# A change to a kernel

A Trainium2 kernel in raw Bass. Each change is traced through the code before it is run; then its result is given, and at the end why.

## The inputs

The reference program's inputs, by name, type and shape:

~~~text
dense_ctx: float32 [512, 16]
ids: int32 [512, 39]
tbl_0: float32 [1000, 16]
tbl_1: float32 [12500, 16]
tbl_2: float32 [1000, 16]
tbl_3: float32 [12500, 16]
tbl_4: float32 [12500, 16]
tbl_5: float32 [12500, 16]
tbl_6: float32 [125000, 16]
tbl_7: float32 [1250, 16]
tbl_8: float32 [125000, 16]
tbl_9: float32 [12500, 16]
tbl_10: float32 [1250, 16]
tbl_11: float32 [12500, 16]
tbl_12: float32 [125000, 16]
tbl_13: float32 [12500, 16]
tbl_14: float32 [1000, 16]
tbl_15: float32 [125000, 16]
tbl_16: float32 [125000, 16]
tbl_17: float32 [1000, 16]
tbl_18: float32 [1250, 16]
tbl_19: float32 [1250, 16]
tbl_20: float32 [125000, 16]
tbl_21: float32 [1000, 16]
tbl_22: float32 [125000, 16]
tbl_23: float32 [12500, 16]
tbl_24: float32 [125000, 16]
tbl_25: float32 [12500, 16]
tbl_26: float32 [1250, 16]
tbl_27: float32 [12500, 16]
tbl_28: float32 [12500, 16]
tbl_29: float32 [1000, 16]
tbl_30: float32 [1000, 16]
tbl_31: float32 [12500, 16]
tbl_32: float32 [125000, 16]
tbl_33: float32 [1000, 16]
tbl_34: float32 [1000, 16]
tbl_35: float32 [12500, 16]
tbl_36: float32 [1250, 16]
tbl_37: float32 [12500, 16]
tbl_38: float32 [125000, 16]
W_top1: float32 [272, 512]
b_top1: float32 [512]
W_top2: float32 [512, 256]
b_top2: float32 [256]
W_top3: float32 [256, 1]
L0_rec_W0: float32 [1521, 128]
L0_rec_W1: float32 [4992, 128]
~~~

## The kernel

This version passes the check below.

~~~python
from contextlib import ExitStack
import concourse.bass as bass
from concourse import mybir
F32 = mybir.dt.float32
F32R = mybir.dt.float32r
BF16 = mybir.dt.bfloat16
I32 = mybir.dt.int32
ALU = mybir.AluOpType
ACT = mybir.ActivationFunctionType
P = 128
B, NF, D, O = 512, 39, 16, 128
CTX, H1, H2 = 16, 512, 256
TILE = 128
TILES = B // TILE
ROTS = NF // 2 + 1
RPT = P // NF
KT = -(-ROTS // RPT)
KROWS = [NF * min(RPT, ROTS - RPT * k) for k in range(KT)]
R = NF * RPT
COLS = 512
GROUPS = TILE * D // COLS
GB = COLS // D
BB = P // D
SUB = GB // BB
MX = NF + 1
PRING = 4
AHEAD = 3
SELS = KT + 1
GS = TILES * GROUPS
M1, M2 = H1 // P, H2 // P
def posted(q):
    return q - 1 if q and q != GROUPS else None
def early(q):
    return q % GROUPS == GROUPS - 1 and GROUPS < q < GS - 1
def turns():
    out = [("parts", 0, 0), ("parts", 0, 1)]
    for q in range(GS):
        if posted(q) is not None:
            out.append(("e", q - 1, 0))
        if early(q):
            out += [("parts", (q + 1) // GROUPS, half) for half in range(2)]
        if posted(q) is not None:
            out += [("z", q - 1, j) for j in range(SUB)]
        if q == GROUPS - 1 or q == GS - 1:
            out += [("e", q, 0)] + [("z", q, j) for j in range(SUB)]
        if q == GROUPS - 1:
            out += [("parts", 1, 0), ("parts", 1, 1)]
    return out
def ahead(q):
    return GROUPS if q < GROUPS else GS
def cin_tower(nc, A, out):
    ctx = ExitStack()
    with ctx:
        def sb(name, shape, dt=F32):
            return ctx.enter_context(nc.sbuf_tensor(name, shape, dt))
        def sem(name):
            return ctx.enter_context(nc.semaphore(name))
        ident = sb("ident", [P, P])
        ident16 = sb("ident16", [P, P], BF16)
        sel = sb("sel", [R, SELS, R], BF16)
        sel_m = sb("sel_m", [R, NF], BF16)
        own = sb("own", [P, BB])
        w0 = sb("w0", [R, KT, O])
        w0_hi = sb("w0_hi", [R, KT, O], F32R)
        w0_lo = sb("w0_lo", [R, KT, O], F32R)
        w0_mirror = sb("w0_mirror", [R, KT, O])
        w1 = sb("w1", [P, NF, O])
        wt1 = sb("wt1", [P, 2, H1])
        wt1_ctx = sb("wt1_ctx", [CTX, H1])
        wt2 = sb("wt2", [P, M1, H2])
        wt3 = sb("wt3", [P, M2])
        b1 = sb("b1", [P, M1])
        b2 = sb("b2", [P, M2])
        ctx_t = sb("ctx_t", [CTX, B])
        ids = sb("ids", [P, TILES, NF], I32)
        emb = sb("emb", [P, TILES, NF * D])
        rest = sb("rest", [P, D, NF])
        parts = sb("parts", [P, D, R], BF16)
        parts_t = [sb(f"parts_t{p}", [R, TILE, D], BF16) for p in range(2)]
        z_sb = [sb(f"z_sb{p}", [P, MX, TILE]) for p in range(2)]
        r2_sb = sb("r2_sb", [P, TILE])
        h1_sb = sb("h1_sb", [P, M1, TILE])
        h2_sb = sb("h2_sb", [P, M2, TILE])
        y_sb = sb("y_sb", [1, B])
        left = [sb(f"left{p}", [R, COLS]) for p in range(2)]
        pairs = [sb(f"pairs{p}", [R, COLS]) for p in range(PRING)]
        pairs_hi = [sb(f"pairs_hi{p}", [R, COLS], F32R) for p in range(PRING)]
        pairs_lo = [sb(f"pairs_lo{p}", [R, COLS], F32R) for p in range(PRING)]
        x1t_sb = sb("x1t_sb", [P, COLS])
        x1_sb = sb("x1_sb", [P, SUB, O])
        diag = [sb(f"diag{p}", [P, SUB, BB, MX]) for p in range(2)]
        bank = [ctx.enter_context(nc.psum_tensor(f"bank{n}", [P, 512], F32)) for n in range(8)]
        ps_sel = bank[0:AHEAD]
        ps_x = bank[3:5]
        ps_mlp = bank[5]
        ps_turn = bank[6:8]
        turn_order = turns()
        def turn_bank(*entry):
            return ps_turn[turn_order.index(entry) % 2]
        s_ids = sem("s_ids")
        s_const = sem("s_const")
        s_w0 = sem("s_w0")
        s_w1 = sem("s_w1")
        s_wt = sem("s_wt")
        s_w0_sum = sem("s_w0_sum")
        s_w0_hi = sem("s_w0_hi")
        s_w0_parts = sem("s_w0_parts")
        s_ones = sem("s_ones")
        s_gather = [sem(f"s_gather{t}") for t in range(TILES)]
        s_hi = sem("s_hi")
        s_rest = sem("s_rest")
        s_mid = sem("s_mid")
        s_parts = sem("s_parts")
        s_pt = sem("s_pt")
        s_parts_t0 = sem("s_parts_t0")
        s_parts_t1 = sem("s_parts_t1")
        s_sel = sem("s_sel")
        s_left = sem("s_left")
        s_pairs = sem("s_pairs")
        s_pairs_hi = sem("s_pairs_hi")
        s_pairs_lo = sem("s_pairs_lo")
        s_l1 = sem("s_l1")
        s_x1t = sem("s_x1t")
        s_xt = sem("s_xt")
        s_x1 = sem("s_x1")
        s_m = sem("s_m")
        s_diag = sem("s_diag")
        s_z = sem("s_z")
        s_z_sb = sem("s_z_sb")
        s_r2 = sem("s_r2")
        s_r2_sb = sem("s_r2_sb")
        s_h1 = sem("s_h1")
        s_h1_sb = sem("s_h1_sb")
        s_h2 = sem("s_h2")
        s_h2_sb = sem("s_h2_sb")
        s_y = sem("s_y")
        s_y_sb = sem("s_y_sb")
        s_out = sem("s_out")
        block = ctx.enter_context(nc.Block())
        @block.sync
        def _(sp):
            sp.dma_start(ids[:, :, :], A["ids"].rearrange("(t p) f -> p t f", p=P)).then_inc(s_ids, 16)
            sp.dma_start(ident16[:, :], A["ident16"].bitcast(BF16)).then_inc(s_const, 16)
            sp.dma_start(ident[:, :], A["ident"]).then_inc(s_const, 16)
            sp.dma_start(sel[:, :, :], A["sel"].bitcast(BF16)).then_inc(s_const, 16)
            sp.dma_start(sel_m[:, :], A["sel_m"].bitcast(BF16)).then_inc(s_const, 16)
            sp.dma_start(own[:, :], A["own"]).then_inc(s_const, 16)
            sp.dma_start(w0[:, :, :], A["w0"]).then_inc(s_w0, 16)
            sp.dma_start(w0_mirror[:, :, :], A["w0_mirror"]).then_inc(s_w0, 16)
            sp.dma_start(w1[:, :, :], A["w1"]).then_inc(s_w1, 16)
            sp.dma_start(wt1[:, :, :], A["wt1"]).then_inc(s_wt, 16)
            sp.dma_start(wt1_ctx[:, :], A["wt1_ctx"]).then_inc(s_wt, 16)
            sp.dma_start(wt2[:, :, :], A["wt2"]).then_inc(s_wt, 16)
            sp.dma_start(wt3[:, :], A["wt3"]).then_inc(s_wt, 16)
            sp.dma_start(b1[:, :], A["b1"]).then_inc(s_wt, 16)
            sp.dma_start(b2[:, :], A["b2"]).then_inc(s_wt, 16)
            sp.dma_start(ctx_t[:, :], A["ctx_t"]).then_inc(s_wt, 16)
            sp.wait_ge(s_y_sb, TILES)
            sp.dma_start(out.rearrange("b o -> o b"), y_sb[:, :]).then_inc(s_out, 16)
            sp.wait_ge(s_out, 16)
        @block.gpsimd
        def _(pool):
            pool.wait_ge(s_ids, 16)
            for t in range(TILES):
                for f in range(NF):
                    nc.gpsimd.indirect_dma_start(
                        out=emb[:, t, f * D:(f + 1) * D], out_offset=None, in_=A[f"tbl_{f}"],
                        in_offset=bass.IndirectOffsetOnAxis(ap=ids[:, t, f:f + 1], axis=0),
                    ).then_inc(s_gather[t], 16)
        @block.scalar
        def _(act):
            def split_hi(t):
                act.wait_ge(s_gather[t], 16 * NF)
                if t:
                    act.wait_ge(s_pt, 2 * t)
                nc.scalar.copy(parts[:, :, 0:NF], emb[:, t, :].rearrange("b (m d) -> b d m", d=D)).then_inc(s_hi, 1)
            def split_mid(t):
                act.wait_ge(s_rest, t + 1)
                nc.scalar.copy(parts[:, :, NF:2 * NF], rest[:, :, :]).then_inc(s_mid, 1)
            def take_parts_t1(t):
                act.wait_ge(s_pt, 2 * t + 2)
                ps = turn_bank("parts", t, 1)[0:R, :].bitcast(BF16)
                nc.scalar.copy(parts_t[t % 2][:, :, D // 2:D].rearrange("r b d -> r d b"),
                               ps.rearrange("r (d b) -> r d b", b=TILE)).then_inc(s_parts_t1, 1)
            def take_left(q):
                act.wait_ge(s_sel, q * SELS + 1)
                if q >= 2:
                    act.wait_ge(s_pairs, (q - 1) * KT)
                nc.scalar.copy(left[q % 2][:, :], ps_sel[q * SELS % AHEAD][0:R, :]).then_inc(s_left, 1)
            def pair_hi(n):
                r = KROWS[n % KT]
                act.wait_ge(s_pairs, n + 1)
                if n >= PRING:
                    act.wait_ge(s_l1, n - PRING + 1)
                nc.scalar.copy(pairs_hi[n % PRING][0:r, :], pairs[n % PRING][0:r, :]).then_inc(s_pairs_hi, 1)
            def take_x1t(q):
                act.wait_ge(s_l1, (q + 1) * KT)
                nc.scalar.copy(x1t_sb[:, :], ps_x[q % 2][:, :]).then_inc(s_x1t, 1)
            def take_x1(q):
                act.wait_ge(s_xt, q + 1)
                nc.scalar.copy(x1_sb[:, :, :], ps_x[q % 2][:, :].rearrange("p (j o) -> p j o", j=SUB)).then_inc(s_x1, 1)
            def take_z(q, j):
                act.wait_ge(s_z, q * SUB + j + 1)
                t, g = divmod(q, GROUPS)
                b0 = g * GB + j * BB
                nc.scalar.copy(z_sb[t % 2][:, :, b0:b0 + BB].rearrange("n m b -> n b m"),
                               turn_bank("z", q, j)[:, 0:BB * MX].rearrange("n (b m) -> n b m", m=MX)).then_inc(s_z_sb, 1)
            def take_r2(t):
                act.wait_ge(s_r2, t + 1)
                nc.scalar.copy(r2_sb[:, :], ps_mlp[:, 0:TILE]).then_inc(s_r2_sb, 1)
            def take_h1(t):
                act.wait_ge(s_h1, t + 1)
                for m in range(M1):
                    last = nc.scalar.activation(h1_sb[:, m, :], ps_mlp[:, m * TILE:(m + 1) * TILE], ACT.Relu,
                                                bias=b1[:, m:m + 1])
                last.then_inc(s_h1_sb, 1)
            def take_h2(t):
                act.wait_ge(s_h2, t + 1)
                for m in range(M2):
                    last = nc.scalar.activation(h2_sb[:, m, :], ps_mlp[:, m * TILE:(m + 1) * TILE], ACT.Relu,
                                                bias=b2[:, m:m + 1])
                last.then_inc(s_h2_sb, 1)
            def take_y(t):
                act.wait_ge(s_y, t + 1)
                nc.scalar.copy(y_sb[:, t * TILE:(t + 1) * TILE], ps_mlp[0:1, 0:TILE]).then_inc(s_y_sb, 1)
            act.wait_ge(s_wt, 16 * 7)
            split_hi(0)
            split_mid(0)
            take_parts_t1(0)
            take_left(0)
            hi = 0
            for q in range(GS):
                for k in range(KT):
                    while hi < min(q * KT + k + AHEAD, ahead(q) * KT):
                        pair_hi(hi)
                        hi += 1
                    if posted(q) is not None:
                        if k == 0:
                            take_x1t(q - 1)
                        if k == 1:
                            take_x1(q - 1)
                        if k >= KT - SUB:
                            take_z(q - 1, k - (KT - SUB))
                    if early(q):
                        t = (q + 1) // GROUPS
                        if k == 0:
                            split_hi(t)
                        if k == 1:
                            split_mid(t)
                        if k == 3:
                            take_parts_t1(t)
                    if k == KT - AHEAD and q + 1 < ahead(q):
                        take_left(q + 1)
                    if q == GROUPS and k == 1:
                        take_h1(0)
                    if q == GROUPS and k == 4:
                        take_h2(0)
                    if q == GROUPS + 1 and k == 0:
                        take_y(0)
                    t, g = q // GROUPS - 1, q % GROUPS
                    if t >= 1:
                        if g == 2 and k == 6:
                            take_r2(t)
                        if g == 3 and k == 1:
                            take_h1(t)
                        if g == 3 and k == 4:
                            take_h2(t)
                        if g == 3 and k == 6:
                            take_y(t)
                if q in (GROUPS - 1, GS - 1):
                    take_x1t(q)
                    take_x1(q)
                    for j in range(SUB):
                        take_z(q, j)
                if q == GROUPS - 1:
                    split_hi(1)
                    split_mid(1)
                    take_r2(0)
                    take_parts_t1(1)
                    take_left(q + 1)
            take_r2(TILES - 1)
            take_h1(TILES - 1)
            take_h2(TILES - 1)
            take_y(TILES - 1)
        @block.vector
        def _(dve):
            def split_rest(t):
                dve.wait_ge(s_hi, t + 1)
                nc.vector.tensor_tensor(rest[:, :, :], emb[:, t, :].rearrange("b (m d) -> b d m", d=D),
                                        parts[:, :, 0:NF], ALU.subtract).then_inc(s_rest, 1)
            def split_lo(t):
                dve.wait_ge(s_mid, t + 1)
                dve.wait_ge(s_rest, t + 1)
                nc.vector.tensor_tensor(parts[:, :, 2 * NF:3 * NF], rest[:, :, :], parts[:, :, NF:2 * NF],
                                        ALU.subtract).then_inc(s_parts, 1)
            def take_parts_t0(t):
                dve.wait_ge(s_pt, 2 * t + 1)
                ps = turn_bank("parts", t, 0)[0:R, :].bitcast(BF16)
                nc.vector.tensor_copy(parts_t[t % 2][:, :, 0:D // 2].rearrange("r b d -> r d b"),
                                      ps.rearrange("r (d b) -> r d b", b=TILE)).then_inc(s_parts_t0, 1)
            def multiply(n):
                q, k = divmod(n, KT)
                r, s = KROWS[k], q * SELS + k + 1
                dve.wait_ge(s_sel, s + 1)
                if k == 0:
                    dve.wait_ge(s_left, q + 1)
                if n >= PRING:
                    dve.wait_ge(s_pairs_hi, n - PRING + 1)
                    dve.wait_ge(s_pairs_lo, n - PRING + 1)
                nc.vector.tensor_tensor(pairs[n % PRING][0:r, :], ps_sel[s % AHEAD][0:r, :],
                                        left[q % 2][0:r, :], ALU.mult).then_inc(s_pairs, 1)
            def pair_lo(n):
                r = KROWS[n % KT]
                dve.wait_ge(s_pairs_hi, n + 1)
                dve.wait_ge(s_pairs, n + 1)
                if n >= PRING:
                    dve.wait_ge(s_l1, n - PRING + 1)
                nc.vector.tensor_tensor(pairs_lo[n % PRING][0:r, :], pairs[n % PRING][0:r, :],
                                        pairs_hi[n % PRING][0:r, :].bitcast(F32), ALU.subtract).then_inc(s_pairs_lo, 1)
            def spread(q, j):
                if j == 0:
                    dve.wait_ge(s_m, q + 1)
                if q >= 2:
                    dve.wait_ge(s_z, (q - 2) * SUB + j + 1)
                e_m = turn_bank("e", q, 0)[:, j * NF:(j + 1) * NF].unsqueeze(1)
                nc.vector.tensor_tensor(diag[q % 2][:, j, :, 0:NF], e_m.to_broadcast([P, BB, NF]),
                                        own[:, :].unsqueeze(2).to_broadcast([P, BB, NF]),
                                        ALU.mult).then_inc(s_diag, 1)
            dve.wait_ge(s_const, 16 * 5)
            for p in range(2):
                nc.vector.tensor_copy(diag[p][:, :, :, NF:MX],
                                      own[:, :].unsqueeze(1).unsqueeze(3).to_broadcast([P, SUB, BB, 1]),
                                      ).then_inc(s_ones, 1)
            dve.wait_ge(s_w0, 16 * 2)
            nc.vector.tensor_tensor(w0[:, :, :], w0[:, :, :], w0_mirror[:, :, :], ALU.add).then_inc(s_w0_sum, 1)
            dve.wait_ge(s_w0_sum, 1)
            nc.vector.tensor_copy(w0_hi[:, :, :], w0[:, :, :]).then_inc(s_w0_hi, 1)
            dve.wait_ge(s_w0_hi, 1)
            nc.vector.tensor_tensor(w0_lo[:, :, :], w0[:, :, :], w0_hi[:, :, :].bitcast(F32),
                                    ALU.subtract).then_inc(s_w0_parts, 1)
            split_rest(0)
            split_lo(0)
            take_parts_t0(0)
            made = low = 0
            for q in range(GS):
                for k in range(KT):
                    while made < min(q * KT + k + AHEAD + 1, ahead(q) * KT):
                        multiply(made)
                        made += 1
                        if low < made - 1:
                            pair_lo(low)
                            low += 1
                    if made == ahead(q) * KT and low < made:
                        pair_lo(low)
                        low += 1
                    if posted(q) is not None and k < 2:
                        for j in range(SUB // 2):
                            spread(q - 1, k * (SUB // 2) + j)
                    if early(q):
                        t = (q + 1) // GROUPS
                        if k == 0:
                            split_rest(t)
                        if k == 1:
                            split_lo(t)
                        if k == 2:
                            take_parts_t0(t)
                if q in (GROUPS - 1, GS - 1):
                    for j in range(SUB):
                        spread(q, j)
                if q == GROUPS - 1:
                    split_rest(1)
                    split_lo(1)
                    take_parts_t0(1)
        @block.tensor
        def _(pe):
            def take_turn(*entry):
                e = turn_order.index(entry)
                if e >= 2:
                    kind, n, j = turn_order[e - 2]
                    if kind == "parts":
                        pe.wait_ge(s_parts_t1 if j else s_parts_t0, n + 1)
                    elif kind == "e":
                        pe.wait_ge(s_diag, (n + 1) * SUB)
                    else:
                        pe.wait_ge(s_z_sb, n * SUB + j + 1)
                return ps_turn[e % 2]
            def transpose_parts(t, half):
                if half == 0:
                    pe.wait_ge(s_parts, t + 1)
                ps = take_turn("parts", t, half)[0:R, :].bitcast(BF16)
                for d in range(D // 2):
                    last = nc.tensor.transpose(ps[:, d * TILE:(d + 1) * TILE],
                                               parts[:, half * (D // 2) + d, :], ident16[:, :])
                last.then_inc(s_pt, 1)
            def select(s):
                q, c = divmod(s, SELS)
                t, g = divmod(q, GROUPS)
                if c == 0 and g == 0:
                    pe.wait_ge(s_parts_t0, t + 1)
                    pe.wait_ge(s_parts_t1, t + 1)
                if s >= AHEAD:
                    q2, c2 = divmod(s - AHEAD, SELS)
                    if c2 == 0:
                        pe.wait_ge(s_left, q2 + 1)
                    else:
                        pe.wait_ge(s_pairs, q2 * KT + c2)
                rows = KROWS[c - 1] if c else R
                nc.tensor.matmul(ps_sel[s % AHEAD][0:rows, :], sel[:, c, 0:rows],
                                 parts_t[t % 2][:, g * GB:(g + 1) * GB, :].rearrange("r b d -> r (b d)"),
                                 start=True, stop=True).then_inc(s_sel, 1)
            def layer1(q, k):
                n, r = q * KT + k, KROWS[k]
                if k == 0 and q >= 2:
                    pe.wait_ge(s_x1, q - 1)
                hi, lo = pairs_hi[n % PRING][0:r, :], pairs_lo[n % PRING][0:r, :]
                pe.wait_ge(s_pairs_hi, n + 1)
                nc.tensor.matmul(ps_x[q % 2][:, :], w0_lo[0:r, k, :], hi, start=(k == 0), stop=False)
                nc.tensor.matmul(ps_x[q % 2][:, :], w0_hi[0:r, k, :], hi, start=False, stop=False)
                pe.wait_ge(s_pairs_lo, n + 1)
                nc.tensor.matmul(ps_x[q % 2][:, :], w0_hi[0:r, k, :], lo, start=False,
                                 stop=(k == KT - 1)).then_inc(s_l1, 1)
            def turn_x1(q):
                pe.wait_ge(s_x1t, q + 1)
                for j in range(SUB):
                    last = nc.tensor.transpose(ps_x[q % 2][:, j * O:(j + 1) * O], x1t_sb[:, j * P:(j + 1) * P],
                                               ident[:, :])
                last.then_inc(s_xt, 1)
            def turn_e(q):
                t, g = divmod(q, GROUPS)
                ps = take_turn("e", q, 0)
                for j in range(SUB):
                    b0 = g * GB + j * BB
                    last = nc.tensor.matmul(ps[:, j * NF:(j + 1) * NF],
                                            parts_t[t % 2][:, b0:b0 + BB, :].rearrange("r b d -> r (b d)"), sel_m[:, :],
                                            start=True, stop=True)
                last.then_inc(s_m, 1)
            def interact(q, j):
                if j == 0:
                    pe.wait_ge(s_x1, q + 1)
                pe.wait_ge(s_diag, q * SUB + j + 1)
                nc.tensor.matmul(take_turn("z", q, j)[:, 0:BB * MX], x1_sb[:, j, :],
                                 diag[q % 2][:, j, :, :].rearrange("p b m -> p (b m)"),
                                 start=True, stop=True).then_inc(s_z, 1)
            def layer2(t, m0, m1):
                if m0 == 0:
                    pe.wait_ge(s_z_sb, (t + 1) * (GROUPS * SUB))
                    if t:
                        pe.wait_ge(s_y_sb, t)
                for m in range(m0, m1):
                    last = nc.tensor.matmul(ps_mlp[:, 0:TILE], w1[:, m, :], z_sb[t % 2][:, m, :],
                                            start=(m == 0), stop=(m == NF - 1))
                if m1 == NF:
                    last.then_inc(s_r2, 1)
            def hidden1(t):
                pe.wait_ge(s_r2_sb, t + 1)
                for m in range(M1):
                    o, w = ps_mlp[:, m * TILE:(m + 1) * TILE], slice(m * P, (m + 1) * P)
                    nc.tensor.matmul(o, wt1[:, 0, w], z_sb[t % 2][:, NF, :], start=True, stop=False)
                    nc.tensor.matmul(o, wt1[:, 1, w], r2_sb[:, :], start=False, stop=False)
                    last = nc.tensor.matmul(o, wt1_ctx[:, w], ctx_t[:, t * TILE:(t + 1) * TILE],
                                            start=False, stop=True)
                last.then_inc(s_h1, 1)
            def hidden2(t):
                pe.wait_ge(s_h1_sb, t + 1)
                for m in range(M2):
                    for c in range(M1):
                        last = nc.tensor.matmul(ps_mlp[:, m * TILE:(m + 1) * TILE], wt2[:, c, m * P:(m + 1) * P],
                                                h1_sb[:, c, :], start=(c == 0), stop=(c == M1 - 1))
                last.then_inc(s_h2, 1)
            def output(t):
                pe.wait_ge(s_h2_sb, t + 1)
                for c in range(M2):
                    last = nc.tensor.matmul(ps_mlp[0:1, 0:TILE], wt3[:, c:c + 1], h2_sb[:, c, :],
                                            start=(c == 0), stop=(c == M2 - 1))
                last.then_inc(s_y, 1)
            pe.wait_ge(s_const, 16 * 5)
            pe.wait_ge(s_w0_parts, 1)
            pe.wait_ge(s_ones, 2)
            pe.wait_ge(s_w1, 16)
            pe.wait_ge(s_wt, 16 * 7)
            transpose_parts(0, 0)
            transpose_parts(0, 1)
            picked = 0
            for q in range(GS):
                if posted(q) is not None:
                    turn_e(q - 1)
                for k in range(KT):
                    while picked < min(q * SELS + k + 2 + AHEAD + (k > AHEAD), ahead(q) * SELS):
                        select(picked)
                        picked += 1
                    layer1(q, k)
                    if early(q) and 2 <= k <= 3:
                        transpose_parts((q + 1) // GROUPS, k - 2)
                    if posted(q) is not None:
                        if k == 1:
                            turn_x1(q - 1)
                        if k >= KT - SUB:
                            interact(q - 1, k - (KT - SUB))
                    if q == GROUPS and k == 3:
                        hidden2(0)
                    if q == GROUPS and k == 6:
                        output(0)
                    t, g = q // GROUPS - 1, q % GROUPS
                    if t >= 1:
                        if g in (1, 2):
                            m = ((g - 1) * KT + k) * 3
                            if m < NF:
                                layer2(t, m, min(m + 3, NF))
                        if g == 3 and k == 0:
                            hidden1(t)
                        if g == 3 and k == 3:
                            hidden2(t)
                        if g == 3 and k == 5:
                            output(t)
                if q in (GROUPS - 1, GS - 1):
                    turn_e(q)
                    turn_x1(q)
                    for j in range(SUB):
                        interact(q, j)
                    layer2(q // GROUPS, 0, NF)
                if q == GROUPS - 1:
                    transpose_parts(1, 0)
                    transpose_parts(1, 1)
                    hidden1(0)
            hidden1(TILES - 1)
            hidden2(TILES - 1)
            output(TILES - 1)
_TABLES = [f"tbl_{f}" for f in range(NF)]
def _laid_out(inputs):
    import numpy as np
    a = {name: np.ascontiguousarray(inputs[name]) for name in ["ids"] + _TABLES}
    c = {}
    w = np.asarray(inputs["L0_rec_W0"])
    w0 = np.zeros((KT * R, O), w.dtype)
    w0_mirror = np.zeros((KT * R, O), w.dtype)
    k, m = np.divmod(np.arange(ROTS * NF), NF)
    n = (m + k) % NF
    w0[:ROTS * NF] = w[m * NF + n]
    w0_mirror[NF:ROTS * NF] = w[(n * NF + m)[NF:]]
    a["w0"] = np.ascontiguousarray(w0.reshape(KT, R, O).transpose(1, 0, 2))
    a["w0_mirror"] = np.ascontiguousarray(w0_mirror.reshape(KT, R, O).transpose(1, 0, 2))
    a["w1"] = np.ascontiguousarray(np.asarray(inputs["L0_rec_W1"]).reshape(NF, O, O).transpose(1, 0, 2))
    wt1 = np.asarray(inputs["W_top1"])
    a["wt1"] = np.ascontiguousarray(wt1[:2 * O].reshape(2, P, H1).transpose(1, 0, 2))
    a["wt1_ctx"] = np.ascontiguousarray(wt1[2 * O:])
    a["wt2"] = np.ascontiguousarray(np.asarray(inputs["W_top2"]).reshape(M1, P, H2).transpose(1, 0, 2))
    a["wt3"] = np.ascontiguousarray(np.asarray(inputs["W_top3"]).reshape(M2, P).T)
    a["b1"] = np.ascontiguousarray(np.asarray(inputs["b_top1"]).reshape(M1, P).T)
    a["b2"] = np.ascontiguousarray(np.asarray(inputs["b_top2"]).reshape(M2, P).T)
    a["ctx_t"] = np.ascontiguousarray(np.asarray(inputs["dense_ctx"]).T)
    one = 0x3F80
    sel = np.zeros((R, SELS, R), np.uint16)
    for col in range(R):
        r, m = divmod(col, NF)
        for part in range(3):
            sel[part * NF + m, 0, col] = one
            for t in range(KT):
                sel[part * NF + (m + RPT * t + r) % NF, 1 + t, col] = one
    c["sel"] = sel
    sel_m = np.zeros((R, NF), np.uint16)
    for row in range(R):
        sel_m[row, row % NF] = one
    c["sel_m"] = sel_m
    own = np.zeros((P, BB), np.float32)
    own[np.arange(P), np.arange(P) // D] = 1
    c["own"] = own
    c["ident"] = np.eye(P, dtype=np.float32)
    c["ident16"] = np.eye(P, dtype=np.uint16) * one
    a.update(c)
    return a
def kernel(**inputs):
    import concourse.bacc as _bacc
    from concourse.bass_utils import run_bass_kernel_spmd as _run
    nc = _bacc.Bacc("TRN2", target_bir_lowering=False, num_devices=1)
    arrays, args = {}, {}
    for name, a in _laid_out(inputs).items():
        arrays[f"in_{name}"] = a
        args[name] = nc.dram_tensor(f"in_{name}", a.shape, mybir.dt.from_np(a.dtype), kind="ExternalInput").ap()
    y = nc.dram_tensor("out_y", (B, 1), F32, kind="ExternalOutput").ap()
    cin_tower(nc, args, y)
    return _run(nc, [arrays], core_ids=[0]).results[0]["out_y"]
~~~

## The check

Each version is built for the chip and then run in the instruction-level simulator with its race detector on. The run must end, and the outputs must be finite and agree with the reference within bounds. A version can fail by a data race, a semaphore race, a deadlock, NaN or inf, wrong values, a read of memory that it has not written, or a refusal by the build. The simulator fills memory that was never written with NaN and refuses most reads of bytes that still belong to an earlier tile. The race detector takes semaphore waits and drains, with what follows from them, as order. Queue order serves between TensorE's matmuls and transposes, except in the row-tile case below; on another engine it does not order a compute instruction's write after an earlier compute instruction's read, whatever the distance. It also counts as data races, when nothing orders them, two engines on one PSUM bank and 32-partition quadrant, reads included; two matmuls from different row tiles of one tiling mode into one bank and quadrant; and two Pool instructions in which different Q7 cores both read or both write the same 16 partitions, the cores being counted from each operand's start partition. A wait on an engine's compute instruction covers its earlier compute instructions. Most reads of SBUF or PSUM bytes last written under another tensor's name are refused, padding included.

## Change 1, to the kernel above

~~~diff
--- before.py
+++ after.py
@@ -234,6 +234,8 @@
                     while hi < min(q * KT + k + AHEAD, ahead(q) * KT):
                         pair_hi(hi)
                         hi += 1
+                    if k == AHEAD and not early(q) and q + 1 < ahead(q):
+                        take_left(q + 1)
                     if posted(q) is not None:
                         if k == 0:
                             take_x1t(q - 1)
@@ -249,8 +251,8 @@
                             split_mid(t)
                         if k == 3:
                             take_parts_t1(t)
-                    if k == KT - AHEAD and q + 1 < ahead(q):
-                        take_left(q + 1)
+                        if k == 4:
+                            take_left(q + 1)
                     if q == GROUPS and k == 1:
                         take_h1(0)
                     if q == GROUPS and k == 4:
@@ -485,7 +487,7 @@
                 if posted(q) is not None:
                     turn_e(q - 1)
                 for k in range(KT):
-                    while picked < min(q * SELS + k + 2 + AHEAD + (k > AHEAD), ahead(q) * SELS):
+                    while picked < min(q * SELS + k + 2 + AHEAD + (k >= AHEAD + early(q)), ahead(q) * SELS):
                         select(picked)
                         picked += 1
                     layer1(q, k)
~~~

### Trace

1. Hunks in order.
- ACT, k loop: adds `take_left(q + 1)` at k == AHEAD (3) for non-early q, after the `pair_hi` loop. It touches `ps_sel`, `left`, `s_sel`, `s_pairs`, `s_left`.
- ACT: the call at k == KT - AHEAD (4) goes. For early q it returns at k == 4 after `take_parts_t1`.
- PE: the bonus in the `picked` bound becomes `(k >= AHEAD + early(q))`. It touches `ps_sel` and `s_sel`.

2. Constants: ROTS = 20, RPT = 3, KT = 7, KROWS six of 117 then 78, GROUPS = 4, SUB = 4, SELS = 8, GS = 16. Early q are 7 and 11.

3. Is `take_left` called exactly once per q? The prologue calls 0. Non-early q = 0, 1, 2 give 1, 2, 3; q = 3 is cut by `q + 1 < ahead(q)` (4 < 4). The call after q = 3 gives 4. q = 4, 5, 6 give 5, 6, 7; early 7 gives 8; 8, 9, 10 give 9, 10, 11; early 11 gives 12; 12, 13, 14 give 13, 14, 15; q = 15 is cut. That is 16 in order, so `s_left` counts match. The dropped guard on early q is true anyway (8 < 16, 12 < 16).

4. Select bounds, non-early. k = 3 was 8q+8 and is now 8q+9, so select 8q+8 moves before `layer1(q, 3)`. k = 4 stays 8q+10 and issues only 8q+9. k = 5 and 6 are unchanged. Early: `k >= 4` equals the old `k > 3`, with no change. For q = 3 and 15 the cap holds at 32 and 128.

5. Can PE stall at select 8q+8 in (q,3)? Its bank held 8q+5, c2 = 5, so it waits `s_pairs` ≥ 7q+5, which is `multiply(7q+4)`. DVE issues that at (q,1), since its bound there is 7q+5. It needs select 8q+5, issued at PE (q,1), and the hi and lo halves of pair 7q. The preceding `pair_lo(7q+2)` needs `s_l1` ≥ 7q-1. The spreads at (q,0) need `turn_e(q-1)`, already issued, and older `s_z`. None needs `layer1(q,3)` or later PE work. For q = 0, select 8 waits for 5 pairs, and multiply 4 needs select 5, picked at k = 1.

6. Can ACT stall at (q,3)? `pair_hi(7q+5)` needs `s_pairs` 7q+6 and `s_l1` ≥ 7q+2. `multiply(7q+5)` needs select 8q+6, issued at PE (q,2), and pairs 7q+1. Then `take_left(q+1)` needs `s_sel` ≥ 8q+9, the moved select. PE reaches it after `layer1(q,2)` and `turn_x1(q-1)`, whose `s_x1t` came from ACT (q,0). `take_z(q-1,0)` now follows `take_left`; the matching `interact` on PE also follows that select. With the old PE bound the select would still come at k = 4, after `interact(q-1,0)`, but the two hunks move together.

7. `interact(q-1,2)` at PE (q,5) needs `s_z_sb` for (q-1,0). ACT supplies that at (q,3) after `take_left`, so no circle. `interact(q-1,0)` looks two turns back to z(q-2,3) or a `parts` entry, already taken. At q = 4, `hidden2(0)` on PE (4,3) needs `take_h1(0)` from ACT (4,1), before the new call.

8. DVE at (q,3): `multiply(7q+7)` waits select 8q+9 and `s_left` ≥ q+2. Select 8q+9 is at PE (q,4) and needs `s_pairs` 7q+6. The work before it is `layer1(q,3)` (pairs 7q+3, both halves made by DVE (q,1) and ACT (q,1)) and `interact(q-1,0)`. This closes without needing multiply 7q+7.

9. Is `left[(q+1) % 2]` overwritten while read? Its last readers are the multiplies of group q-1. `act.wait_ge(s_pairs, (q - 1) * KT)` with argument q+1 gives 7q, which is all of them. `take_left(1)` writes an untouched buffer.

10. PSUM. Bank (8q+8) % 3: the DVE read of 8q+5 ends before the matmul by the step 5 wait; ACT reads after `s_sel` 8q+9; the next writer, select 8q+11, waits `s_left` ≥ q+2. Other live selects lie in the other two banks. The rows written are 117, all of what ACT reads.

11. A new tile's first select needs `parts_t`. It arises from q = 3 (capped, issued in q = 4 after the transposes) and from 7 and 11, where timing stays old: transposes at k = 2, 3, select at k = 4, ACT `take_parts_t1` at k = 3. This explains the early exception and leaves it intact.

12. No operand, shape or semaphore value changed, and every semaphore keeps one incrementing engine, so no build or semaphore fault appears. The riskiest access is the earlier select 8q+8 with its earlier ACT read; `pe.wait_ge(s_pairs, q2 * KT + c2)` closes the bank and `multiply(7q+4)` at DVE (q,1) closes progress. The forecast is a pass.

Verdict before the run: it passes the check (chance of passing: 95 in 100).

### Result

The version passed the check.

## Why change 1 passed

A near version deadlocked:

~~~text
DeadlockException: Deadlock detected!
simulate(): machine quiescent with 5 timeline(s) still parked — deadlock:
  Core 0: PE waits for ACT, ACT waits for PE.
  Core 0: PE is stuck at I-2928 (EventSemaphore, just before kernel.py:408): s_parts_t1 (Sem119) is 2 and must be >= 3. ACT I-840 (TensorCopy, kernel.py:183) would add 1, but comes 3 instructions after I-835, where ACT is stuck; 1 more instruction would add to it.
  Core 0: ACT is stuck at I-835 (EventSemaphore, just before kernel.py:189): s_sel (Sem120) is 64 and must be >= 65. PE I-2929 (Matmult, kernel.py:408) would add 1, but comes 1 instruction after I-2928, where PE is stuck; 63 more instructions would add to it.
[cut]
~~~

From that version to this one:

~~~diff
--- before.py
+++ after.py
@@ -235,5 +235,5 @@
                         pair_hi(hi)
                         hi += 1
-                    if k == AHEAD and q + 1 < ahead(q):
+                    if k == AHEAD and not early(q) and q + 1 < ahead(q):
                         take_left(q + 1)
                     if posted(q) is not None:
@@ -252,4 +252,6 @@
                         if k == 3:
                             take_parts_t1(t)
+                        if k == 4:
+                            take_left(q + 1)
                     if q == GROUPS and k == 1:
                         take_h1(0)
@@ -486,5 +488,5 @@
                     turn_e(q - 1)
                 for k in range(KT):
-                    while picked < min(q * SELS + k + 2 + AHEAD + (k >= AHEAD), ahead(q) * SELS):
+                    while picked < min(q * SELS + k + 2 + AHEAD + (k >= AHEAD + early(q)), ahead(q) * SELS):
                         select(picked)
                         picked += 1
~~~

The delicate place is the first select of a new batch tile, select 64 at q = 7 and 96 at q = 11. `select` there waits for `s_parts_t0` and `s_parts_t1` to reach t + 1. The second half of `parts_t` needs PE's `transpose_parts(t, 1)` and ACT's `take_parts_t1(t)`, both placed at k == 3.

The near version put both consumers too early. On ACT, `take_left(8)` preceded `take_parts_t1(2)`: ACT waits for `s_sel` >= 65 and has 64. PE stands before that select, needing `s_parts_t1` >= 3 and finding 2. The message names this pair. PE's `(k >= AHEAD)` also put select 64 before its own `transpose_parts(2, 1)`, so by the code moving only ACT's call would still have hung (not run).

Here `not early(q)` and the call at k == 4 put `take_left` after `take_parts_t1`. `(k >= AHEAD + early(q))` keeps the select at k = 4, after both transposes.

For other q, the earlier select 8q+8 waits for `s_pairs` 7q+5. `multiply(7q+4)` supplies it at DVE (q,1), and `take_left(q + 1)` waits for 7q multiplies before overwriting `left`. The rule, from the code: in-order engines must not meet a wait before the work of their own that it depends on.

On a chip. No chip run of this version is shown, and a pass in the simulator leaves that open.

The trace in hindsight. The forecast was right. Step 11 decided it: it found that new-tile selects keep transposes at k = 2 and 3, the select at k = 4, and `take_parts_t1` at k = 3. It stated the early exception's purpose without following the circle that an early k = 3 placement makes; the near run supplies that. The semaphore values of steps 5, 6 and 8 recount correctly: `s_pairs` 7q+5, `s_sel` 8q+9 and `s_pairs` 7q+6. Steps 4 and 9 also hold. Step 8 has one false placement: the DVE bound `q * KT + k + AHEAD + 1` is 7q+7 at k = 3, so `multiply(7q+7)` comes at DVE (q,4), not (q,3). The waits that the step lists and its conclusion stand. The pass settles for the simulator the progress questions of steps 5 to 8.

To carry over. When a wait and its matching producer are moved earlier in a software-pipelined loop, check the iterations where the moved work crosses into a new tile: on each in-order engine, the work that the wait depends on must still be issued before it.
